# Selecting three edge tiles per chunk on the tensor engine instead of two, with the selections spread through the chunk

A Trainium2 kernel in raw Bass, reviewed for correctness before it was run.

## The reference

~~~python
import numpy as np
import jax
import jax.numpy as jnp
def _softmax(x, axis=-1):
    return jax.nn.softmax(x, axis=axis)
def _gelu(x):
    return jax.nn.gelu(x, approximate=True)
def _silu(x):
    return jax.nn.silu(x)
def _sigmoid(x):
    return jax.nn.sigmoid(x)
def _layernorm(x, axis=-1, eps=1e-05):
    m = jnp.mean(x, axis=axis, keepdims=True)
    v = jnp.var(x, axis=axis, keepdims=True)
    return (x - m) / jnp.sqrt(v + eps)
def _scatter_add(tgt, idx, src, axis=0):
    return tgt.at[idx].add(src)
def _segment_sum(src, seg, n):
    return jax.ops.segment_sum(src, seg, n)
kernel_name = 'mk_gnn_preln_d1_gnn_r8_5e6148'
def setup_inputs(seed: int=0):
    np.random.seed(seed)
    _w = jnp.asarray
    def _rec_inputs():
        import jax
        import jax.numpy as jnp
        _gk = jax.random.key(seed)
        x = -0.0005121 + 1.001 * jax.random.normal(jax.random.fold_in(_gk, 1), (12500, 32), jnp.float32)
        src = jax.random.randint(jax.random.fold_in(_gk, 2), (400000,), 0, 12500, jnp.int32)
        dst = jax.random.randint(jax.random.fold_in(_gk, 3), (400000,), 0, 12500, jnp.int32)
        _o = jnp.argsort(dst, stable=True)
        src = src[_o]
        dst = dst[_o]
        edge_attr_16 = 0.00012405 + 0.99998 * jax.random.normal(jax.random.fold_in(_gk, 11), (400000, 16), jnp.float32)
        edge_type_8 = jax.random.randint(jax.random.fold_in(_gk, 13), (400000,), 0, 8, jnp.int32)
        node_type_4 = jax.random.randint(jax.random.fold_in(_gk, 14), (12500,), 0, 4, jnp.int32)
        return (x, src, dst, edge_attr_16, edge_type_8, node_type_4)
    x, src, dst, edge_attr_16, edge_type_8, node_type_4 = _rec_inputs()
    def _L0_gnn_setup():
        import jax, jax.numpy as jnp
        import numpy as np
        N = 12500
        E = 200000
        IN = 32
        OUT = 32
        NT = 4
        ET = 8
        ETE = 16
        ED = 16
        EAE = 16
        SLOPE = 0.2
        def _lrelu(v):
            return jnp.where(v >= 0, v, SLOPE * v)
        key = jax.random.key(seed)
        ks = jax.random.split(key, 10)
        x = jax.random.normal(ks[0], (N, IN), jnp.float32)
        edge_index = jax.random.randint(ks[1], (2, E), 0, N)
        node_type = jax.random.randint(ks[2], (N,), 0, NT)
        edge_type = jax.random.randint(ks[3], (E,), 0, ET)
        edge_attr = jax.random.normal(ks[4], (E, ED), jnp.float32)
        s = 1.0 / np.sqrt(IN)
        hetero_w = jax.random.uniform(ks[5], (NT, IN, OUT), jnp.float32, -s, s)
        hetero_b = jnp.zeros((NT, OUT), jnp.float32)
        edge_type_emb = jax.random.normal(ks[6], (ET, ETE), jnp.float32)
        edge_attr_w = jax.random.normal(ks[7], (ED, EAE), jnp.float32) / np.sqrt(ED)
        att_w = jax.random.normal(ks[8], (2 * OUT + ETE + EAE, 1), jnp.float32) * 0.1
        lin_w = jax.random.normal(ks[9], (OUT + EAE, OUT), jnp.float32) / np.sqrt(OUT + EAE)
        return dict(x=x, edge_attr=edge_attr, hetero_w=hetero_w, hetero_b=hetero_b, edge_type_emb=edge_type_emb, edge_attr_w=edge_attr_w, att_w=att_w, lin_w=lin_w, edge_index=edge_index, node_type=node_type, edge_type=edge_type)
    _L0_gnn_all = _L0_gnn_setup()
    _L0_gnn_in = {k: v for k, v in _L0_gnn_all.items() if k in ('hetero_w', 'hetero_b', 'edge_type_emb', 'edge_attr_w', 'att_w', 'lin_w')}
    del _L0_gnn_all
    return {'x': x, 'src': src, 'dst': dst, 'edge_attr_16': edge_attr_16, 'edge_type_8': edge_type_8, 'node_type_4': node_type_4, 'L0_gnn_hetero_w': _L0_gnn_in['hetero_w'], 'L0_gnn_hetero_b': _L0_gnn_in['hetero_b'], 'L0_gnn_edge_type_emb': _L0_gnn_in['edge_type_emb'], 'L0_gnn_edge_attr_w': _L0_gnn_in['edge_attr_w'], 'L0_gnn_att_w': _L0_gnn_in['att_w'], 'L0_gnn_lin_w': _L0_gnn_in['lin_w']}
def reference(x, src, dst, edge_attr_16, edge_type_8, node_type_4, L0_gnn_hetero_w, L0_gnn_hetero_b, L0_gnn_edge_type_emb, L0_gnn_edge_attr_w, L0_gnn_att_w, L0_gnn_lin_w):
    import jax
    import jax.numpy as jnp
    def _L0_gnn_ref(x, edge_attr, hetero_w, hetero_b, edge_type_emb, edge_attr_w, att_w, lin_w, edge_index, node_type, edge_type):
        import jax, jax.numpy as jnp
        import numpy as np
        N = 12500
        E = 200000
        IN = 32
        OUT = 32
        NT = 4
        ET = 8
        ETE = 16
        ED = 16
        EAE = 16
        SLOPE = 0.2
        def _lrelu(v):
            return jnp.where(v >= 0, v, SLOPE * v)
        xl = jnp.einsum('ni,nio->no', x, hetero_w[node_type]) + hetero_b[node_type]
        src, dst = (edge_index[0], edge_index[1])
        ete = _lrelu(edge_type_emb[edge_type])
        eae = _lrelu(edge_attr @ edge_attr_w)
        x_i = xl[dst]
        x_j = xl[src]
        alpha = _lrelu(jnp.concatenate([x_i, x_j, ete, eae], axis=-1) @ att_w)
        amax = jax.ops.segment_max(alpha, dst, num_segments=N)
        alpha = jnp.exp(alpha - amax[dst])
        denom = jax.ops.segment_sum(alpha, dst, num_segments=N)
        alpha = alpha / (denom[dst] + 1e-16)
        msg = jnp.concatenate([x_j, eae], axis=-1) @ lin_w * alpha
        out = jax.ops.segment_sum(msg, dst, num_segments=N)
        return out
    edge_index = jnp.stack([src, dst])
    h = jnp.maximum(_layernorm(x, axis=-1), 0.0)
    x = x + _L0_gnn_ref(h, edge_attr_16, L0_gnn_hetero_w, L0_gnn_hetero_b, L0_gnn_edge_type_emb, L0_gnn_edge_attr_w, L0_gnn_att_w, L0_gnn_lin_w, edge_index, node_type_4, edge_type_8)
    return x
_drawn_inputs = setup_inputs
def setup_inputs(seed=0):
    import zlib
    import numpy as np
    out = dict(_drawn_inputs(seed))
    spreads = {'L0_gnn_hetero_b': (0.0, 0.1)}
    factors = {'L0_gnn_edge_type_emb': 4.747}
    for name, (base, spread) in spreads.items():
        noise = np.random.default_rng([zlib.crc32(name.encode()), seed]).standard_normal(out[name].shape)
        drawn = base * np.exp(spread * noise) if base else spread * noise
        out[name] = jnp.asarray(drawn.astype(out[name].dtype))
    for name, factor in factors.items():
        out[name] = (out[name] * factor).astype(out[name].dtype)
    return out
~~~

## The kernel before

This version passed the check below.

Parts that the change does not touch are left out, as marked.

~~~python
import concourse.bass as bass
from concourse import mybir
from contextlib import ExitStack
N_NODES = 12500
N_EDGES = 400000
F_IN = 32
F_EDGE = 16
N_NODE_TYPES = 4
N_EDGE_TYPES = 8
SLOPE = 0.2
P = 128
EPP = N_EDGES // P
NPP = -(-N_NODES // P)
N_PAD = P * NPP
T = 25
CHUNKS = EPP // T
U = 5
ITERS = CHUNKS // U
TURN = T // 5
AHEAD = 2
BLOCK = 5
BPC = T // BLOCK
N_BLOCKS = N_EDGES // BLOCK
NO_ROWS = 10
DIGITS = (98, 4, 4, 8, 8)
DIGIT_AT = (0, 98, 102, 106, 114)
KD = sum(DIGITS)
LO = 128
PICK_T = 4
PICKS = -(-T // PICK_T)
SIGNS_AFTER = PICKS - 2
TS = (2, 2, 2, 2, 2)
TS_BEFORE = (0, 2, 4, 6, 8)
TS_ITER = sum(TS)
TSM = max(TS)
SEL = CHUNKS * TSM
G = 5
TG = T // G
YW = F_IN + 2
NG = 7
GN = NPP // NG
VW = F_IN + 1
RW = F_IN + 3
HALF = VW - F_IN // 2
META = 2 * T + 1
BIG = 3.0e38
OUT_OF = -float(2 ** 126)
ROUND = 12582912.0
N7 = 7
NODE_ITERS = NPP // N7
WARM_UP = 14
MB = N7 * N_NODE_TYPES
def gnn_kernel(nc, x, meta, dst_rows, dst_tmajor, type_tmajor, sel_src, row_edges, row_last, edge_attr_t, node_type,
               hetero_wT, hetero_bT, edge_type_emb, edge_attr_w, att_w, lin_w, out):
    fp32, bf16, i32 = mybir.dt.float32, mybir.dt.bfloat16, mybir.dt.int32
    ALU, ACT, AX = mybir.AluOpType, mybir.ActivationFunctionType, mybir.AxisListType
    ds = bass.ds
    table_dram = nc.dram_tensor("table_dram", (N_PAD, YW), fp32, kind="Internal").ap()
    digit_dram = nc.dram_tensor("digit_dram", (len(DIGITS), CHUNKS, T * P), bf16, kind="Internal").ap()
    score_dram = nc.dram_tensor("score_dram", (N_PAD,), fp32, kind="Internal").ap()
    sel_code_dram = nc.dram_tensor("sel_code_dram", (CHUNKS, TSM * P), mybir.dt.float16, kind="Internal").ap()
    rows_dram = nc.dram_tensor("rows_dram", (N_EDGES + N_PAD * BLOCK, RW), fp32, kind="Internal").ap()
    rows_pm = rows_dram[0:N_EDGES, :].rearrange("(p e) f -> p e f", p=P)
    rows_after = rows_dram[1:N_EDGES + 1, :].rearrange("(p e) f -> p e f", p=P)
    node_rows = rows_dram[N_EDGES:N_EDGES + N_PAD * BLOCK, :].rearrange("(p n) f -> p n f", p=P)
    row_blocks = rows_dram.rearrange("(b j) f -> b (j f)", j=BLOCK)
    ctx = ExitStack()
    with ctx:
        def sb(name, shape, dt=fp32):
            return ctx.enter_context(nc.sbuf_tensor(name, shape, dt))
        def sem(name):
            return ctx.enter_context(nc.semaphore(name))
        ident = sb("ident", [P, P])
        part = sb("part", [P, 1])
        free98 = sb("free98", [P, NPP])
        free128 = sb("free128", [P, P])
        half128 = sb("half128", [P, P])
        node_id = sb("node_id", [P, NPP])
        part_group = sb("part_group", [P, NG])
        group_row = sb("group_row", [MB, N7])
        group_sel = sb("group_sel", [MB, N7])
        types8 = sb("types8", [P, N_EDGE_TYPES])
        scores_w = sb("scores_w", [F_IN, YW])
        het_wT = sb("het_wT", [F_IN, P])
        het_bT = sb("het_bT", [F_IN, N_NODE_TYPES])
        node_w = sb("node_w", [P, YW])
        het_bT7 = sb("het_bT7", [F_IN, N7, N_NODE_TYPES])
        node_b = sb("node_b", [MB, YW])
        node_b7 = sb("node_b7", [MB, N7, YW])
        attr_w = sb("attr_w", [G * F_EDGE, G * F_EDGE])
        msg_w = sb("msg_w", [G * F_EDGE, G * VW])
        emb = sb("emb", [P, N_EDGE_TYPES, F_EDGE])
        emb_act = sb("emb_act", [P, N_EDGE_TYPES, F_EDGE])
        att_type = sb("att_type", [P, F_EDGE])
        type_score = sb("type_score", [P, N_EDGE_TYPES])
        parts = sb("parts", [P, 3, NG, VW * GN], bf16)
        x_sb = parts[:].rearrange("p k g m -> p (k g m)").bitcast(fp32)[:, 0:NPP * F_IN].rearrange(
            "p (n f) -> p n f", f=F_IN)
        h = sb("h", [P, NPP, F_IN])
        node_buf = sb("node_buf", [P, NPP * RW])
        table = node_buf[:, 0:NPP * YW].rearrange("p (n f) -> p n f", f=YW)
        def in_node_buf(at, shape, parts=P):
            size = shape[0] * shape[1]
            return node_buf[0:parts, at:at + size].rearrange("p (a b) -> p a b", b=shape[1])
        stat = sb("stat", [P, 4, NPP])
        ntype = sb("ntype", [P, NPP], i32)
        ntype_f = sb("ntype_f", [P, NPP])
        tmask = sb("tmask", [P, NPP, N_NODE_TYPES])
        hm = [sb(f"hm{k}", [P, N7, P]) for k in range(2)]
        hmask = [sb(f"hmask{k}", [P, MB]) for k in range(2)]
        hmT = [sb(f"hmT{k}", [P, N7 * P]) for k in range(2)]
        maskT = [sb(f"maskT{k}", [MB, P]) for k in range(2)]
        s_node = sb("s_node", [P, NPP])
        s_full = sb("s_full", [P, LO])
        s_rest = sb("s_rest", [P, LO])
        s_dst = sb("s_dst", [P, 3, LO], bf16)
        lo_digit = [sb(f"lo_digit{k}", [P, LO]) for k in range(3)]
        out_of = sb("out_of", [P, LO])
        row_base = sb("row_base", [P, 6])
        row_code = sb("row_code", [P, 1])
        digit_pen = sb("digit_pen", [P, 3])
        type_col = sb("type_col", [P, 1])
        type_row = sb("type_row", [P, N_EDGE_TYPES])
        dst_f = sb("dst_f", [P, EPP])
        hi_f = sb("hi_f", [P, EPP])
        dst_i = hi_f[:].bitcast(i32)
        meta_sb = [sb(f"meta{u}", [P, META], i32) for u in range(U)]
        attr_sb = [sb(f"attr{u}", [G * F_EDGE, TG * P]) for u in range(U)]
# ... lines 129 to 199 left out
        def bank(name, n=1):
            return ctx.enter_context(nc.psum_tensor(name, [P, n, 512], fp32))
# ... lines 202 to 315 left out
        def selected(i, u):
            return i * TS_ITER + TS_BEFORE[u]
        def start_at_one(eng, *sems):
            for s in sems:
# ... lines 320 to 412 left out
        def _(pool):
# ... lines 414 to 430 left out
            def gather_chunk(i, u, first):
                c = i * U + u - AHEAD
                phases = ((picked, count(c * PICKS + 2)), (picked, count(c * PICKS + 4)), (picked, count(c * PICKS + 7)),
                          (msg_added, count(c + 1)), (sums_ready, count(c + 1)))
                pool.wait_ge(meta_in[u], (i + 1) * 16)
                pool.sem_inc(gather_turns, 1)
                for k, (phase, reached) in enumerate(phases):
                    if not first:
                        pool.wait_ge(phase, reached)
                        pool.sem_inc(gather_turns, 1)
                    for t in range(k * TURN, min((k + 1) * TURN, T - TS[u])):
                        nc.gpsimd.indirect_dma_start(
                            gath[u][:, t, :], None, table_dram,
# ... lines 444 to 484 left out
        def _(act):
# ... lines 486 to 516 left out
            def scale_attr(c):
                act.wait_ge(attr_mm, c + 1)
                act.wait_ge(eae_ready, count(c))
                nc.scalar.mul(eae_s, ps_attr[0:G * F_EDGE, :, 0:TG * P // 2], SLOPE).then_inc(eae_scaled, 1)
            def chunk(i, u, final):
                c = i * U + u
                act.wait_ge(places_ready, c + 1)
# ... lines 524 to 537 left out
                nc.scalar.copy(keep[:, :, 1:T + 1], wts[:, 1:2, :].broadcast_to([P, VW, T])).then_inc(
                    keep_ready, 1)
                if not final:
                    scale_attr(c + 1)
                act.wait_ge(sums_ready, count(c + 1))
# ... lines 543 to 563 left out
        def _(pe):
            pe.sem_inc(tab_mm, 2)
            start_at_one(pe, pick_mm, msg_mm, sel_mm, signs_mm)
            pe.wait_ge(weights_in, 9 * 16)
            nc.tensor.matmul(ps_misc[:, 0, 0:YW], het_wT[:], scores_w[:], start=True, stop=True)
            pe.wait_ge(node_b7_ready, 1)
            nc.tensor.matmul(ps_misc[0:MB, 0, YW:2 * YW], het_bT7[:].rearrange("f a b -> f (a b)"), scores_w[:],
                             start=True, stop=True).then_inc(node_w_mm, 1)
            pe.wait_ge(consts, 2)
            pe.wait_ge(node_w_sb, 1)
            pe.wait_ge(node_b7_ready, 2)
            def transposes(n, k):
                pe.wait_ge(hm_ready, n + 1)
                if not isinstance(n, int) or n:
                    pe.wait_ge(hmT_sb, n)
                    pe.wait_ge(maskT_sb, n)
                nc.tensor.transpose(ps_msg[0:MB, k, 0:P], hmask[k][:], ident[:])
                for j in range(N7):
                    last = nc.tensor.transpose(ps_hmT[k][:, j // 4, j % 4 * P:(j % 4 + 1) * P], hm[k][:, j, :],
                                               ident[:])
                last.then_inc(hmT_mm, 1)
            def products(n, k):
                pe.wait_ge(hmT_sb, count(n + 1))
                pe.wait_ge(maskT_sb, count(n + 1))
                pe.wait_ge(tab_sb, n + 1)
                nc.tensor.matmul(ps_misc[:, k, 0:N7 * YW], maskT[k][:], node_b7[:].rearrange("p a b -> p (a b)"),
                                 start=True, stop=False)
                for j in range(N7):
                    last = nc.tensor.matmul(ps_misc[:, k, j * YW:(j + 1) * YW], hmT[k][:, j * P:(j + 1) * P],
                                            node_w[:], start=False, stop=(j == N7 - 1))
                last.then_inc(tab_mm, 1)
            pe.wait_ge(zeros_ready, 1)
            pe.wait_ge(dev_ready, 1)
            zeros = sums[:].rearrange("p f t -> p (f t)").bitcast(bf16)
            for _ in range(WARM_UP):
                nc.tensor.matmul(ps_pick[:, 0, 0:512], zeros[:, 0:P], zeros[:, 0:512], start=True, stop=True)
            transposes(0, 0)
            with pe.Fori(0, NODE_ITERS // 2 - 1) as i:
                transposes(i * 2 + 1, 1)
                products(i * 2, 0)
                transposes(i * 2 + 2, 0)
                products(i * 2 + 1, 1)
            transposes(NODE_ITERS - 1, 1)
            products(NODE_ITERS - 2, 0)
            products(NODE_ITERS - 1, 1)
            pe.wait_ge(falls_ready, 1)
            nc.tensor.matmul(ps_misc[:, 0, 0:1], before_me[:], falls[:, 0:1], start=True, stop=True).then_inc(
                falls_mm, 1)
            pe.wait_ge(s_parts, 1)
            pe.wait_ge(diag_in, 3 * G * 16)
            def select(i, u, j):
                pe.wait_ge(sel_onehot_ready if j else sel_first_ready, i * U + u + 1)
                pe.wait_ge(sel_read, count(selected(i, u) + j))
                for g in range(NG):
                    for k in range(3):
                        last = nc.tensor.matmul(ps_sel, sel_onehot[:, g, j * P:(j + 1) * P],
                                                parts[:, k, g, :], start=(g == 0 and k == 0),
                                                stop=(g == NG - 1 and k == 2))
                last.then_inc(sel_mm, 1)
            def dst_scores(c, g):
                pe.wait_ge(onehot_ready, c + 1)
                pe.wait_ge(picked, count(c * PICKS + (g - 1 if g else 0)))
                if g == 1:
                    pe.wait_ge(signs_summed, count(c))
                for t in range(g * PICK_T, min(T, (g + 1) * PICK_T)):
                    j = t - g * PICK_T
                    for k in range(3):
                        last = nc.tensor.matmul(ps_pick[:, g % 2, j * LO:(j + 1) * LO],
                                                onehot[0:KD, t * P:(t + 1) * P], s_dst[0:KD, k, :],
                                                start=(k == 0), stop=(k == 2))
                last.then_inc(pick_mm, 1)
            def attr_product(i, u):
                pe.wait_ge(attr_in[u], (i + 1) * 16)
                for b in range(2):
                    last = nc.tensor.matmul(ps_attr[0:G * F_EDGE, b, 0:TG * P // 2], attr_w[:],
                                            attr_sb[u][:, b * (TG * P // 2):(b + 1) * (TG * P // 2)],
                                            start=True, stop=True)
                last.then_inc(attr_mm, 1)
            def chunk(i, u, final):
                c = i * U + u
                after = (i if u < U - 1 else i + 1, (u + 1) % U)
                dst_scores(c, 0)
                dst_scores(c, 1)
                if not final:
                    select(*after, 0)
                dst_scores(c, 2)
                dst_scores(c, 3)
                pe.wait_ge(eae_ready, count(c + 1))
                if not final:
                    attr_product(*after)
                pe.wait_ge(msg_used, count(2 * c))
                eae_flat = eae.rearrange("k a b -> k (a b)")
                for g in range(TG):
                    last = nc.tensor.matmul(ps_msg[:, g // 3, g % 3 * G * VW:(g % 3 + 1) * G * VW],
                                            eae_flat[:, g * P:(g + 1) * P], msg_w[:], start=True, stop=True)
                last.then_inc(msg_mm, 1)
                for g in range(4, PICKS):
                    dst_scores(c, g)
                pe.wait_ge(signs_ready, c + 1)
                pe.wait_ge(picked, count(c * PICKS + SIGNS_AFTER + 1))
                for t in range(BPC):
                    last = nc.tensor.matmul(ps_signs, sign_hi[:, t, :], sign_lo[:, t, :], start=(t == 0),
                                            stop=(t == BPC - 1))
                last.then_inc(signs_mm, 1)
                if not final:
                    select(*after, 1)
            attr_product(0, 0)
            pe.wait_ge(parts_ready, 1)
            for j in range(TS[0]):
                select(0, 0, j)
            with pe.Fori(0, ITERS - 1) as i:
                for u in range(U):
                    chunk(i, u, False)
            for u in range(U):
                chunk(ITERS - 1, u, u == U - 1)
            pe.wait_ge(sign_parts_ready, 1)
            for k in range(3):
                last = nc.tensor.matmul(ps_misc[:, 1, 0:NPP], differ[:], sign_parts[:, k, :], start=(k == 0),
                                        stop=(k == 2))
            last.then_inc(differ_mm, 1)
            flag = is_unsorted(pe)
            with pe.If(flag < 1):
                pe.wait_ge(tails_in, 16)
                pe.wait_ge(head_idx_ready, 1)
                nc.tensor.transpose(ps_misc[:, 0, 0:P], mtail[:], ident[:]).then_inc(mtail_mm, 1)
                pe.wait_ge(texp_done, 1)
                nc.tensor.transpose(ps_misc[:, 0, P:2 * P], wtail[:], ident[:]).then_inc(wtailT_mm, 1)
                pe.wait_ge(wtailT_sb, 1)
                nc.tensor.matmul(ps_misc[:, 0, 2 * P:2 * P + VW], wtailT[:], tails[:, 0:VW], start=True,
                                 stop=True).then_inc(tsum_mm, 1)
            with pe.If(flag >= 1):
                with pe.Fori(0, EPP) as t:
                    pe.wait_ge(merge_keys, t + 1)
                    nc.tensor.transpose(ps_misc[:, 0, 0:P], mtail[:], ident[:])
                    nc.tensor.transpose(ps_misc[:, 0, P:2 * P], contrib[:], ident[:]).then_inc(merge_keys_mm, 1)
                    pe.wait_ge(merge_exp, t + 1)
                    nc.tensor.transpose(ps_misc[:, 1, 0:P], wtail[:], ident[:]).then_inc(merge_wT_mm, 1)
                    pe.wait_ge(merge_wT_sb, t + 1)
                    nc.tensor.matmul(ps_misc[:, 1, 2 * P:2 * P + VW], wtailT[:], tile_rows[:, 0:VW], start=True,
                                     stop=True).then_inc(merge_sum_mm, 1)
        @block.vector
        def _(dve):
            v = nc.vector
            dve.sem_inc(tab_sb, 2)
            start_at_one(dve, maskT_sb, eae_ready, signs_summed, picked, msg_added, msg_used, sums_ready, sel_read)
            steps = [0]
            def done(ins, at=0):
                steps[0] += 1
                ins.then_inc(dve_step, 1)
                dve.wait_ge(dve_step, at + steps[0])
            def step(ins):
                steps[0] += 1
                ins.then_inc(dve_step, 1)
                return steps[0]
            def need(k, at):
                dve.wait_ge(dve_step, at + k)
            def stage(own_steps):
                taken = [0]
                def stage_done(ins, at=0):
                    taken[0] += 1
                    ins.then_inc(own_steps, 1)
                    dve.wait_ge(own_steps, at + taken[0])
                return stage_done
            def dst_first(u):
                return dstc[u][:, 1:T + 1].rearrange("p (a b) -> p a b", b=BLOCK)[:, :, 0]
            placed = [0]
            def place(n, i, u, at=0):
                if n == 0:
                    dve.wait_ge(meta_in[u], (i + 1) * 16)
                    placed[0] = step(v.tensor_copy(dstc[u][:], meta_sb[u][:, T:2 * T + 1]))
                    return
                need(placed[0], at)
                if n == 1:
                    placed[0] = step(v.tensor_scalar(hic[u][:], dst_first(u), 1.0 / NPP, 0.5 / NPP - 0.5,
                                                     ALU.mult, ALU.add))
                elif n == 2:
                    placed[0] = step(v.tensor_scalar(hic[u][:], hic[u][:], ROUND, ROUND, ALU.add, ALU.subtract))
                else:
                    v.scalar_tensor_tensor(loc[u][:], hic[u][:], -float(NPP), dst_first(u), ALU.mult,
                                           ALU.add).then_inc(places_ready, 1)
            v.memset(keep[:, :, 0:1], 0.0)
            v.memset(sums[:], 0.0).then_inc(zeros_ready, 1)
            v.memset(sign_sums[:], 0.0)
            v.memset(no_rows[:, :, 0:VW], 0.0)
            v.memset(no_rows[:, :, VW:VW + 1], -BIG)
            v.memset(no_rows[:, :, VW + 1:RW], -1.0).then_inc(node_rows_ready, 1)
            done(v.memset(mrun[:], 0.0))
            dve.wait_ge(weights_in, 9 * 16)
            v.tensor_copy(het_bT7[:], het_bT[:].unsqueeze(1).broadcast_to([F_IN, N7, N_NODE_TYPES])).then_inc(
                node_b7_ready, 1)
            dve.wait_ge(x_in, 32)
            sq = table[:, :, 0:F_IN]
            done(v.tensor_reduce(stat[:, 0, :], x_sb, AX.X, ALU.add))
            done(v.tensor_scalar(stat[:, 1, :], stat[:, 0, :], 1.0 / F_IN, None, ALU.mult))
            done(v.tensor_tensor(h[:], x_sb, stat[:, 1, :].unsqueeze(2).broadcast_to([P, NPP, F_IN]), ALU.subtract))
            done(v.tensor_tensor(sq, h[:], h[:], ALU.mult))
            done(v.tensor_reduce(stat[:, 0, :], sq, AX.X, ALU.add))
            v.tensor_scalar(stat[:, 2, :], stat[:, 0, :], 1.0 / F_IN, 1e-5, ALU.mult, ALU.add).then_inc(var_ready, 1)
            done(v.tensor_copy(ntype_f[:], ntype[:]))
            dve.wait_ge(consts, 12)
            done(v.tensor_tensor(tmask[:], ntype_f[:].unsqueeze(2).broadcast_to([P, NPP, N_NODE_TYPES]),
# ... lines 765 to 865 left out
            done(v.tensor_copy(s_dst[:, 2, :], s_rest[:]))
            v.tensor_tensor(s_dst[:, 0, :], s_dst[:, 0, :], out_of[:], ALU.add).then_inc(s_parts, 1)
            for n in range(4):
                place(n, 0, 0)
            v.tensor_scalar(half128[:], free128[:], 0.5, None, ALU.add)
            done(v.tensor_scalar(wtail[:], free128[:], part[:, 0:1], None, ALU.subtract))
            v.tensor_scalar(mtail[:], wtail[:], 1.0, None, ALU.is_equal)
            done(v.tensor_scalar(wtailT[:], wtail[:], -(P - 1.0), None, ALU.is_equal))
            done(v.tensor_tensor(mtail[:], wtailT[:], mtail[:], ALU.subtract))
            v.tensor_tensor(differ[:], ident[:], mtail[:], ALU.add)
            done(v.tensor_copy(redge[:], redge_i[:]))
            done(v.tensor_copy(rlast[:], rlast_i[:]))
            done(v.tensor_copy(hi_f[:], dst_f[:].bitcast(i32)))
            v.memset(before_me[:], 1.0)
            done(v.scalar_tensor_tensor(dst_f[:, 0:EPP - 1], hi_f[:, 0:EPP - 1], 1.0, hi_f[:, 1:EPP], ALU.mult,
                                        ALU.is_gt, accum_out=falls[:, 0:1]))
            done(v.tensor_tensor(falls[:, 1:2], redge[:, 2:3], redge[:, 0:1], ALU.is_gt))
            v.tensor_tensor(falls[:, 0:1], falls[:, 0:1], falls[:, 1:2], ALU.add).then_inc(falls_ready, 1)
            dve.wait_ge(falls_mm, 1)
            done(v.tensor_scalar(unsorted[:], ps_misc[:, 0, 0:1], 1.0, None, ALU.min))
            v.tensor_copy(unsorted_i[:], unsorted[:]).then_inc(unsorted_ready, 1)
            v.tensor_scalar(dst_f[:], hi_f[:], redge[:, 0:1], 0.0, ALU.is_equal, ALU.add,
                            accum_out=head[:, 0:1]).then_inc(head_counted, 1)
            dve.wait_ge(head_counted, 1)
            done(v.scalar_tensor_tensor(head[:, 1:2], part[:], float(EPP), head[:, 0:1], ALU.mult, ALU.add))
            done(v.tensor_scalar(head[:, 1:2], head[:, 1:2], -1.0, None, ALU.add))
            done(v.tensor_tensor(head[:, 2:3], redge[:, 0:1], redge[:, 2:3], ALU.is_equal))
            done(v.tensor_tensor(head[:, 3:4], redge[:, 1:2], redge[:, 3:4], ALU.is_equal))
            done(v.scalar_tensor_tensor(head[:, 3:4], head[:, 0:1], float(EPP), head[:, 3:4], ALU.is_equal, ALU.mult))
            done(v.scalar_tensor_tensor(head[:, 4:5], head[:, 3:4], 0.0, head[:, 2:3], ALU.is_equal, ALU.mult))
            done(v.tensor_scalar(head[:, 5:6], head[:, 4:5], -float(2 ** 21), float(2 ** 21), ALU.mult, ALU.add))
            done(v.tensor_tensor(head[:, 5:6], head[:, 5:6], head[:, 1:2], ALU.add))
            done(v.tensor_copy(head_idx[:, 0:1], head[:, 1:2]))
            done(v.tensor_copy(head_idx[:, 1:2], head[:, 5:6]))
            done(v.tensor_scalar(contrib[:], free128[:], part[:, 0:1], None, ALU.is_lt))
            done(v.scalar_tensor_tensor(contrib[:], rlast[:], redge[:, 0:1], contrib[:], ALU.is_equal, ALU.mult))
            def select_onehots(u, tiles, ready):
                for g in range(NG):
                    last = v.tensor_scalar(sel_onehot[:, g, tiles], code_sb[u][:, tiles], part_group[:, g:g + 1],
                                           None, ALU.is_equal)
                last.then_inc(ready, 1)
            def select_first(i, u):
                c = i * U + u
                dve.wait_ge(code_in[u], (i + 1) * 16)
                if not isinstance(c, int) or c:
                    dve.wait_ge(sel_mm, count(selected(i, u) - TS[u - 1] + 1))
                select_onehots(u, slice(0, P), sel_first_ready)
            def select_others(i, u):
                c = i * U + u
                dve.wait_ge(sel_mm, count(selected(i, u)))
                select_onehots(u, slice(P, TS[u] * P), sel_onehot_ready)
                return step(v.tensor_tensor(sel_mask[:], sel_node[:, ds(c * TSM, TSM)].unsqueeze(2).broadcast_to(
                    [P, TSM, GN]), free98[:, 0:GN].unsqueeze(1).broadcast_to([P, TSM, GN]), ALU.is_equal))
            def take_product(i, u, j):
                dve.wait_ge(sel_mm, count(selected(i, u) + j + 1))
                v.tensor_tensor(sel_prod, ps_sel.rearrange("p (f n) -> p f n", n=GN),
                                sel_mask[:, j:j + 1, :].broadcast_to([P, VW, GN]), ALU.mult).then_inc(sel_read, 1)
            def take_sum(i, u, j):
                dve.wait_ge(sel_read, count(selected(i, u) + j + 1))
                return step(v.tensor_reduce(gath[u][:, T - 1 - j, 0:VW], sel_prod, AX.X, ALU.add))
            def picks(c, g):
                dve.wait_ge(pick_mm, count(c * PICKS + g + 1))
                tiles = slice(g * PICK_T, min(T, (g + 1) * PICK_T))
                n = tiles.stop - tiles.start
                v.tensor_reduce(dscore[:, tiles], ps_pick[:, g % 2, 0:n * LO].rearrange("p (t m) -> p t m", m=LO),
                                AX.X, ALU.max).then_inc(picked, 1)
            def sum_signs(c):
                dve.wait_ge(signs_mm, count(c + 1))
                dve.wait_ge(signs_summed, count(c))
                v.tensor_tensor(sign_sums[:], sign_sums[:], ps_signs, ALU.add).then_inc(signs_summed, 1)
            def dst_onehot(i, u):
                dve.wait_ge(hib_in[u], (i + 1) * 16 * len(DIGITS))
                v.tensor_scalar(onehot[0:KD, :], hib_sb[u][0:KD, :], row_code[0:KD, :], None, ALU.is_equal).then_inc(
                    onehot_ready, 1)
            def chunk(i, u, at, final):
                c = i * U + u
                after = (i if u < U - 1 else i + 1, (u + 1) % U)
                k_pen = step(v.tensor_tensor(pen[:], dstc[u][:, 1:T + 1], dstc[u][:, 0:T], ALU.is_equal))
                picks(c, 0)
                need(k_pen, at)
                step(v.tensor_scalar(pen[:], pen[:], BIG, BIG, ALU.mult, ALU.subtract))
                picks(c, 1)
                dve.wait_ge(eae_scaled, c + 1)
                dve.wait_ge(msg_mm, count(c))
                v.tensor_tensor(eae, eae_s, ps_attr[0:G * F_EDGE, :, 0:TG * P // 2], ALU.max).then_inc(
                    eae_ready, 1)
                if not final:
                    k_sel = select_others(*after)
                    need(k_sel, at)
                    take_product(*after, 0)
                picks(c, 2)
                if not final:
                    take_sum(*after, 0)
                    if not isinstance(i, int) or c + 2 < CHUNKS:
                        select_first(i if u < U - 2 else i + 1, (u + 2) % U)
                for g in range(3, PICKS):
                    picks(c, g)
                if not final:
                    dst_onehot(*after)
                dve.wait_ge(gathered[u], (i + 1) * (16 * (T - TS[u])))
                dve.wait_ge(msg_mm, count(c + 1))
                for part_of_it, tiles in msg_parts:
                    last = v.tensor_tensor(part_of_it, gath[u][:, tiles, 0:VW], part_of_it, ALU.add)
                last.then_inc(msg_added, 1)
                step(v.tensor_copy(mrun[:, 0:1], mrun[:, T:T + 1]))
                dve.wait_ge(msg_added, count(c + 1))
                dve.wait_ge(picked, count((c + 1) * PICKS))
                for part_of_it, tiles in msg_parts:
                    last = v.tensor_tensor(alpha[:, tiles], part_of_it[:, :, F_IN], dscore[:, tiles], ALU.add)
                k = step(last)
                need(k, at)
                k = step(v.scalar_tensor_tensor(alpha[:], alpha[:], SLOPE, alpha[:], ALU.mult, ALU.max))
                need(k, at)
                k = step(v.tensor_tensor_scan(mrun[:, 1:T + 1], pen[:], alpha[:], mrun[:, 0:1], ALU.add, ALU.max))
                if not final:
                    place(0, *after, at)
                need(k, at)
                k = step(v.tensor_tensor(args[:, 1, :], mrun[:, 0:T], pen[:], ALU.add))
                v.tensor_tensor(args[:, 0, :], alpha[:], mrun[:, 1:T + 1], ALU.subtract)
                need(k, at)
                v.tensor_tensor(args[:, 1, :], args[:, 1, :], mrun[:, 1:T + 1], ALU.subtract).then_inc(
                    args_ready, 1)
                if not final:
                    place(1, *after, at)
                sum_signs(c)
                dve.wait_ge(sums_ready, count(c))
                if not final:
                    place(2, *after, at)
                    place(3, *after, at)
                for n, (f0, f1) in enumerate(halves):
                    fn = min(f1, F_IN)
                    v.tensor_copy(terms[:, 0:f1 - f0, 0:1], sums[:, f0:f1, T:T + 1])
                    if n == 0:
                        dve.wait_ge(exp_done, c + 1)
                    else:
                        v.tensor_copy(terms[:, F_IN - f0, 1:T + 1], wts[:, 0, :])
                    for part_of_it, tiles in msg_parts:
                        last = v.tensor_tensor(
                            terms[:, 0:fn - f0, 1 + tiles.start:1 + tiles.stop].rearrange("p f t -> p t f"),
                            part_of_it[:, :, f0:fn], wts[:, 0, tiles].unsqueeze(2).broadcast_to(
                                [P, tiles.stop - tiles.start, fn - f0]), ALU.mult)
                    last.then_inc(msg_used, 1)
                    if n == 0:
                        dve.wait_ge(keep_ready, c + 1)
                        dve.wait_ge(rows_sums, count(c))
                    dve.wait_ge(msg_used, count(2 * c + n + 1))
                    last = v.tensor_tensor_scan(sums[:, f0:f1, :].rearrange("p f t -> p (f t)"),
                                                keep[:, f0:f1, :].rearrange("p f t -> p (f t)"),
                                                terms[:, 0:f1 - f0, :].rearrange("p f t -> p (f t)"), 0.0, ALU.mult, ALU.add)
                    if n == 0:
                        need(step(last), at)
                last.then_inc(sums_ready, 1)
                if not final:
                    take_product(*after, 1)
                    take_sum(*after, 1)
            dve.wait_ge(table_out, 16)
            select_first(0, 0)
            need(select_others(0, 0), 0)
            dst_onehot(0, 0)
            for j in range(TS[0]):
                take_product(0, 0, j)
                need(take_sum(0, 0, j), 0)
            select_first(0, 1)
            before = steps[0]
            STEPS = U * 12 + TS_ITER
            with dve.Fori(0, ITERS - 1) as i:
                for u in range(U):
                    chunk(i, u, i * STEPS, False)
            assert steps[0] == before + STEPS
            steps[0] = before + STEPS * (ITERS - 1)
            for u in range(U):
                chunk(ITERS - 1, u, 0, u == U - 1)
            dve.wait_ge(signs_summed, count(CHUNKS))
            done(v.tensor_copy(sign_parts[:, 0, :], sign_sums[:]))
            done(v.tensor_tensor(cnt[:], sign_sums[:], sign_parts[:, 0, :], ALU.subtract))
            done(v.tensor_copy(sign_parts[:, 1, :], cnt[:]))
            done(v.tensor_tensor(cnt[:], cnt[:], sign_parts[:, 1, :], ALU.subtract))
            v.tensor_copy(sign_parts[:, 2, :], cnt[:]).then_inc(sign_parts_ready, 1)
            dve.wait_ge(differ_mm, 1)
            done(v.tensor_scalar(fix[:, 0:1], ps_misc[:, 1, NPP - 1:NPP], -0.25, N_BLOCKS / 2 - 1.0, ALU.mult,
                                 ALU.add))
            done(v.scalar_tensor_tensor(fix[:, 0:1], sign_sums[:, NPP - 1:NPP], 0.5, fix[:, 0:1], ALU.mult, ALU.add))
            done(v.tensor_scalar(cnt[:], ps_misc[:, 1, 0:NPP], 0.25, fix[:, 0:1], ALU.mult, ALU.add))
            done(v.tensor_scalar(cnt[:], cnt[:], 0.0, None, ALU.max))
            done(v.tensor_scalar(scale[:, 0, :], node_id[:, 0:NPP], float(N_BLOCKS), None, ALU.add))
            done(v.tensor_tensor(scale[:, 0, :], scale[:, 0, :], cnt[:], ALU.subtract))
            done(v.scalar_tensor_tensor(cnt[:], scale[:, 0, :], unsorted[:, 0:1], cnt[:], ALU.mult, ALU.add))
            v.tensor_copy(pos[:], cnt[:]).then_inc(pos_ready, 1)
            flag = is_unsorted(dve)
            with dve.If(flag < 1):
                joined_step = stage(join_step)
# ... lines 1057 to 1074 left out
            with dve.If(flag >= 1):
# ... lines 1076 to 1078 left out
                STEPS = 14
# ... lines 1080 to 1139 left out
def kernel(x, src, dst, edge_attr_16, edge_type_8, node_type_4, L0_gnn_hetero_w, L0_gnn_hetero_b,
# ... lines 1141 to 1177 left out
    for name in list(arrays):
        arrays[name] = np.ascontiguousarray(arrays[name])
        args.append(nc.dram_tensor(name, arrays[name].shape, mybir.dt.from_np(arrays[name].dtype),
                                   kind="ExternalInput").ap())
    out = nc.dram_tensor("out_dram", (P, NPP, F_IN), mybir.dt.float32, kind="ExternalOutput").ap()
# ... lines 1183 to 1186 left out
~~~

## The change

Each chunk of 25 edge tiles takes some source-node rows from an on-chip one-hot product and the rest from indirect DMAs on the Pool queue. The change raises the on-chip share from two tiles to three, so the Pool queue issues 22 gathers per chunk instead of 23. The tensor engine spreads the three selections for the next chunk through the current one: after the second score group, after the message products and after the sign counts. The vector engine takes the selected rows between its own score reductions and at the end of the chunk.

~~~diff
--- before.py
+++ after.py
@@ -28,10 +28,10 @@
 LO = 128
 PICK_T = 4
 PICKS = -(-T // PICK_T)
 SIGNS_AFTER = PICKS - 2
-TS = (2, 2, 2, 2, 2)
-TS_BEFORE = (0, 2, 4, 6, 8)
+TS = (3, 3, 3, 3, 3)
+TS_BEFORE = (0, 3, 6, 9, 12)
 TS_ITER = sum(TS)
 TSM = max(TS)
 SEL = CHUNKS * TSM
 G = 5
@@ -656,8 +656,10 @@
                 for g in range(TG):
                     last = nc.tensor.matmul(ps_msg[:, g // 3, g % 3 * G * VW:(g % 3 + 1) * G * VW],
                                             eae_flat[:, g * P:(g + 1) * P], msg_w[:], start=True, stop=True)
                 last.then_inc(msg_mm, 1)
+                if not final:
+                    select(*after, 1)
                 for g in range(4, PICKS):
                     dst_scores(c, g)
                 pe.wait_ge(signs_ready, c + 1)
                 pe.wait_ge(picked, count(c * PICKS + SIGNS_AFTER + 1))
@@ -665,9 +667,9 @@
                     last = nc.tensor.matmul(ps_signs, sign_hi[:, t, :], sign_lo[:, t, :], start=(t == 0),
                                             stop=(t == BPC - 1))
                 last.then_inc(signs_mm, 1)
                 if not final:
-                    select(*after, 1)
+                    select(*after, 2)
             attr_product(0, 0)
             pe.wait_ge(parts_ready, 1)
             for j in range(TS[0]):
                 select(0, 0, j)
@@ -957,9 +959,13 @@
                 if not final:
                     take_sum(*after, 0)
                     if not isinstance(i, int) or c + 2 < CHUNKS:
                         select_first(i if u < U - 2 else i + 1, (u + 2) % U)
-                for g in range(3, PICKS):
+                picks(c, 3)
+                if not final:
+                    take_product(*after, 1)
+                    k_take = take_sum(*after, 1)
+                for g in range(4, PICKS):
                     picks(c, g)
                 if not final:
                     dst_onehot(*after)
                 dve.wait_ge(gathered[u], (i + 1) * (16 * (T - TS[u])))
~~~

## The check

The check is the build for the chip, then a run in the instruction-level simulator with its race detector on. The run must end, and the outputs must be finite and agree with the reference within bounds. The ways it can end:

A. it passes
B. a data race: two accesses to the same memory (SBUF, PSUM or DRAM) that nothing orders, a PSUM bank conflict among them
C. a semaphore race: a wait that different increments can meet, or an increment or clear that is not ordered with a wait and can change what the wait sees
D. deadlock or hang: instructions wait on each other for ever, whether the build finds the cycle, the simulator stops, or the run times out
E. NaN or inf turns up in an output or on the way
F. wrong values: finite, but they differ from the reference by more than the check allows
G. a read of memory that was never written or still holds another tile's data, or an access out of bounds
H. the build refuses the kernel: no space, an operand or instruction that the hardware rules do not allow, or a check of the builder such as low-precision accumulation
I. the chip stops the program with an error

## The review, before the run

**Constants.** `TS_BEFORE` = (0, 3, 6, 9, 12) is the prefix sum of `TS`, and `TS_ITER` = 15. Pool issues tiles 0 to 21 under `min((k + 1) * TURN, T - TS[u])`. The vector engine waits for `16 * (T - TS[u])`, and both sides use 22. Rows 24, 23 and 22 of `gath[u]` must therefore come from `take_sum(..., j)` with j = 0, 1, 2, through `T - 1 - j`.

**`ps_sel`, `sel_mm` and `sel_read` (least trust).** In one chunk PE now calls `select(*after, 0)`, `select(*after, 1)` and `select(*after, 2)`. DVE calls `take_product(*after, 0)` after the eae step and `take_product(*after, 1)` after `picks(c, 3)`. The tail after `last.then_inc(sums_ready, 1)` is outside every hunk, so it still reads `take_product(*after, 1)` and `take_sum(*after, 1)`. Nothing in the loop takes j = 2.

Let S = `selected(*after)`, and leave out the starting offset of one.
- PE's third select waits for `sel_read` at S+2, which the second product supplies. It then issues 21 matmuls into `ps_sel`, and its last one brings `sel_mm` to S+3.
- DVE's third product waits for `sel_mm` at S+1+1 = S+2, which it has already seen. It does not wait for S+3.

PE's write and DVE's read of the one `ps_sel` region are therefore unordered.

No other wait closes this. The last PE event that DVE waits for before the tail is `signs_mm`, in `sum_signs(c)`, and PE increments it before `select(*after, 2)`. `exp_done`, `keep_ready` and `rows_sums` do not come from PE, and no visible line makes them follow the third select. After `sum_signs`, DVE has the terms and two scans left while PE runs 21 matmuls of 462 columns, so real overlap is plausible. The PSUM page of the Trainium skill says that a TensorE write and a VectorE read of one bank and quadrant at the same time are a collision, not arbitrated.

**`sel_prod`.** The tail's `take_sum` waits for `sel_read` at S+1+1 = S+2, already met by the second product. It reads `sel_prod` without waiting for the third product's write. The Trainium skill's VectorE page says the per-instruction drain does not make a same-engine read after write safe. Also, `take_product(*after, 1)` after `picks(c, 3)` overwrites `sel_prod` with no wait on the first `take_sum`, and `k_take` is never used.

**`gath` row 22.** The tail writes row 23 a second time, with mask 1. For chunk 1 onwards no gather and no in-loop selection writes row 22. Only the prologue writes it, for `gath[0]`. If the race were ignored, `msg_added` in chunk 1 would read a row that no visible line writes, and later uses of `gath[0]` would read a stale one. This comes after the race at the end of chunk 0.

**Counts.** These hide the slip. Three products still add three to `sel_read`, so PE's next `select` is released. Three `take_sum` steps plus 12 others give 15 per chunk, and `U * 12 + TS_ITER` = 75, so the assertion holds.

**Deadlock.** `select(*after, 1)` needs `sel_onehot_ready` and the first product, and both precede `picks(c, 2)` on DVE. DVE's second product follows `picks(c, 3)`, and PE issues that select before score group 4. No cycle appears.

**`sel_onehot`.** `select_first` touches only columns 0 to 127 and waits for `selected - TS[u-1] + 1`, so select 0 is done. `select_others` waits for all three selections of the preceding chunk. Safe.

**Prologue.** It loops `range(TS[0])` on both engines, with `need` between takes. Safe.

**Space and hidden code.** `SEL` grows from 250 to 375, and the one-hot and code buffers grow by half. The left-out allocations and selection setup cannot be checked, so some risk of a build refusal stays.

**Numerics.** The exact three-part bf16 split is unchanged.

Chances: A 1%, B 84%, C 1%, D 1%, E 3%, F 1%, G 4%, H 5%, I 0%.

Forecast: B

## The result

The version failed with a data race.

~~~text
RaceCondition: Single-core race (core 0)
WRITE(h) without proper synchronization with prior op READ(h) which is DVE instruction #219, but this WRITE is only synchronized with DVE instructions through #217.
Prior Instruction I-4609 : DVE TensorReduce wait:S[sel_read]>=R[DVE_tmp_4600] out=[dt.float32@gath1_set+816:[[850, 128], [1, 33]]] in=[dt.float32@h_set+2450:[[3136, 128], [14, 33], [1, 14]]] op=AluOpType.add axis=AxisListType.X  update:S[dve_step]++1
Current Instruction I-4630 : DVE TensorTensor wait:S[sel_mm]>=R[DVE_tmp_4627] out=[dt.float32@h_set+2450:[[3136, 128], [1, 462]]] in=[dt.float32@ps_misc_set:[[1024, 128], [1, 462]], dt.float32@sel_mask_set+14:[[42, 128], [0, 33], [1, 14]]] op=AluOpType.mult  update:S[sel_read]++1
~~~

## The repair

A later version passed the same check. Against the failing version:

~~~diff
--- before.py
+++ after.py
@@ -951,23 +951,24 @@
                 dve.wait_ge(msg_mm, count(c))
                 v.tensor_tensor(eae, eae_s, ps_attr[0:G * F_EDGE, :, 0:TG * P // 2], ALU.max).then_inc(
                     eae_ready, 1)
                 if not final:
                     k_sel = select_others(*after)
                     need(k_sel, at)
                     take_product(*after, 0)
                 picks(c, 2)
                 if not final:
-                    take_sum(*after, 0)
+                    k_take = take_sum(*after, 0)
                     if not isinstance(i, int) or c + 2 < CHUNKS:
                         select_first(i if u < U - 2 else i + 1, (u + 2) % U)
                 picks(c, 3)
                 if not final:
+                    need(k_take, at)
                     take_product(*after, 1)
                     k_take = take_sum(*after, 1)
                 for g in range(4, PICKS):
                     picks(c, g)
                 if not final:
                     dst_onehot(*after)
                 dve.wait_ge(gathered[u], (i + 1) * (16 * (T - TS[u])))
                 dve.wait_ge(msg_mm, count(c + 1))
                 for part_of_it, tiles in msg_parts:
@@ -1016,20 +1017,21 @@
                         dve.wait_ge(rows_sums, count(c))
                     dve.wait_ge(msg_used, count(2 * c + n + 1))
                     last = v.tensor_tensor_scan(sums[:, f0:f1, :].rearrange("p f t -> p (f t)"),
                                                 keep[:, f0:f1, :].rearrange("p f t -> p (f t)"),
                                                 terms[:, 0:f1 - f0, :].rearrange("p f t -> p (f t)"), 0.0, ALU.mult, ALU.add)
                     if n == 0:
                         need(step(last), at)
                 last.then_inc(sums_ready, 1)
                 if not final:
-                    take_product(*after, 1)
-                    take_sum(*after, 1)
+                    need(k_take, at)
+                    take_product(*after, 2)
+                    take_sum(*after, 2)
             dve.wait_ge(table_out, 16)
             select_first(0, 0)
             need(select_others(0, 0), 0)
             dst_onehot(0, 0)
             for j in range(TS[0]):
                 take_product(0, 0, j)
                 need(take_sum(0, 0, j), 0)
             select_first(0, 1)
             before = steps[0]
~~~

## Which parts matter

Each of these was run through the same check:

- only the part of the repair at lines 960 to 960 (from `take_sum(*after, 0)`) of the failing version: failed with a data race, as before
- only the part of the repair at lines 1025 to 1026 (from `take_product(*after, 1)`) of the failing version: failed with a data race, as before
- the repair without its part at lines 965 to 965 (from `take_product(*after, 1)`) of the failing version: failed with a data race, as before
- the repair without its part at lines 1025 to 1026 (from `take_product(*after, 1)`) of the failing version: failed with a data race ("PsumBankConflict: PSUM bank conflict (core 0): DVE READ(ps_misc) and the earlier PE WRITE(ps_misc) both use PSUM bank 6, partitions 0-31, and nothing orders them: the earlier instruction is PE instruction #456 and engine DVE is only synchronized with PE instructions through #435. Two engines may not access one 2048-byte PSUM bank within the same 32-partition quadrant at the same time, reads included and whether or not their bytes overlap (here partitions 0-127 on PE and 0-127 on DVE): the bank is one single-ported RAM per partition and the hardware does ")

## Why

**Which instructions.** The prior instruction reads `h_set+2450` (the storage of `sel_prod`) and writes `gath1_set+816`. A `gath` row has `YW` = 34 columns, and 816 / 34 = 24 = `T - 1 - j` with j = 0. It is therefore `take_sum(*after, 0)` for chunk slot 1, traced while a chunk with u = 0 runs.

The current instruction writes the same 462 columns and reads `sel_mask_set+14`. One mask is `GN` = 14 wide, so this is a product with j = 1.

In `chunk`, two places trace such a product: the new one after `picks(c, 3)`, and the old tail. Before the tail, `need(k, at)` on later `dve_step` values already covers the first sum, so the reported write is the new one.

**Why nothing orders them.** Between the sum and the new product stand `select_first` and `picks(c, 3)`, and neither waits on `dve_step`.

The new product waits on `sel_mm`. PE's second select was itself released by `sel_read`, which the first product raised, so that path carries DVE progress only up to the first product. PE's score group 3 adds no more, because the latest vector instruction it waits for is `picks(c, 1)`.

In code order the first product, `picks(c, 2)` and the first sum follow one another. That fits #217, #218 and #219, and the tool's "only synchronized with DVE instructions through #217".

The first sum increments `dve_step`, but the changed code drops the value it returns. With two tiles this was harmless. The tail product came after later `need` calls, and the next chunk's product j = 0 comes after `need(k_sel, at)`. The new product is the first one placed with no such wait before it.

**The second fault.** The tail kept `take_product(*after, 1)` and `take_sum(*after, 1)` while PE issues `select(*after, 2)`. The tail waits for a `sel_mm` value it has already seen, so nothing orders its read of `ps_sel` after the third select.

The repair without lines 1025 to 1026 shows this: DVE's read of `ps_misc` against PE #456, with DVE synchronized only through #435. The difference is 21, which equals the `NG` × 3 matmuls of one select and fits `signs_mm` as the last PE event DVE had seen. By the code, `gath` row 22 also gets no writer inside the loop; no run shows its effect.

**The repair.** `need(k_take, at)` at line 965 removes the reported race. It makes the first sum finish before its buffer is overwritten, and without it the run fails as before. It is a cure.

Line 960 only supplies its value, and alone it fails as before. Line 965 cannot stand without it, since `k_take` would be used before any assignment in `chunk` (not run).

Lines 1025 to 1026 remove the second fault, and alone they leave the first. Within that part, the index 2 makes the product wait for the third select, makes the sum wait for its own product, and writes row 22. The `need(k_take, at)` there looks redundant, because later steps on the same counter were already awaited. That split was not run.

**Not settled.** The report does not print the loop trip.

## On a chip

The reported overwrite would probably do no harm on a chip: the vector engine is a strict FIFO with a pipe drain between operations, though one that is not held starts earlier (Trainium skill, VectorE and TensorE pages), and eight other vector instructions lie between the two by the code. No page measures this write-after-read case. The stale tail index would do harm by the code, since row 22 is not refreshed. Its `ps_sel` read can also collide with the third select, which the Trainium skill's PSUM page says ends with status 1004 and wrong data.

## The review in hindsight

The forecast was right. The step that decided it was tracing the unchanged tail with its semaphore counts and seeing that nothing in the loop takes j = 2. The repair without lines 1025 to 1026 confirms that race, and its instruction numbers fit `signs_mm` as the last PE event.

The tool reported a different race first. The review did name it, in one sentence: `take_product(*after, 1)` "overwrites `sel_prod` with no wait on the first `take_sum`, and `k_take` is never used". The flaw is order: it gave `ps_sel` the least trust and led with the race "at the end of chunk 0", though the `sel_prod` overwrite comes earlier in the same chunk on the vector queue. The read-after-write rule in that paragraph belongs to the tail's sum, where it applies; for the overwrite, a write that follows a read, the review gave no rule.

## What to carry to other kernels

When a producer–consumer pair moves into the middle of a loop body, list for each buffer it reuses the wait that ordered the old position, and check that this wait still stands before the new one. A checker can require that wait even between two instructions of one engine. When a count grows from two to three, read every place that names an index by a literal, the unchanged ones too: increment totals and step assertions can still balance while one index is taken twice and another never. After one race is fixed, go on looking, since a second one can stand behind it.
